# A change to a kernel

A Trainium2 kernel in raw Bass. Each change is traced through the code before it is run; then its result is given, and at the end why.

## The inputs

The reference program's inputs, by name, type and shape:

~~~text
x: float32 [16, 56, 128]
ctx_768: float32 [16, 1500, 96]
L0_attn_W_qkv: float32 [128, 384]
L0_attn_b_qkv: float32 [384]
L0_attn_W_out: float32 [128, 128]
L0_attn_b_out: float32 [128]
L0_xattn_Wq: float32 [128, 1024]
L0_xattn_Wkv: float32 [96, 2048]
L0_xattn_Wproj: float32 [1024, 128]
L0_xattn_bproj: float32 [128]
L0_ffn_gate_w: float32 [8, 128]
L0_ffn_ln_gamma: float32 [128]
L0_ffn_ln_beta: float32 [128]
L0_ffn_fc1s: float32 [8, 512, 128]
L0_ffn_b1s: float32 [8, 512]
L0_ffn_fc2s: float32 [8, 128, 512]
L0_ffn_b2s: float32 [8, 128]
~~~

## The kernel

This version passes the check below. Parts that the changes do not touch are left out, as marked.

~~~python
from contextlib import ExitStack
import concourse.bass as bass
from concourse import mybir
F32 = mybir.dt.float32
F16 = mybir.dt.float16
I32 = mybir.dt.int32
ALU = mybir.AluOpType
ACT = mybir.ActivationFunctionType
X = mybir.AxisListType.X
P = 128
EPS = 1e-5
def decoder_layer(nc, x, ctx_768, W_qkv, b_qkv, W_out, b_out, Wq, Wkv, Wproj, bproj,
                  gate_w, ln_gamma, ln_beta, fc1s, b1s, fc2s, b2s, out):
    B, N, C = x.shape
    L, E = ctx_768.shape[1:]
    H = 16
    DH = C // H
    DK = Wq.shape[1] // H
    T = B * N
    ROWS = H * N
    TILES = ROWS // P
    KP = 125
    KC = L // KP
    GROUPS = 3
    GB = KC // GROUPS
    GW = GB * KP
    NE, F = fc1s.shape[:2]
    FC = F // P
    CAP = T // NE
    TT = T // CAP
    REP = P // NE
    ROUNDS = 7
    SCALE = float(DK) ** -0.5
    ATT = float(C) ** -0.5
    HALF = T // 2
    ctx = ExitStack()
    with ctx:
        def sb(name, shape, dt=F32):
            return ctx.enter_context(nc.sbuf_tensor(name, shape, dt))
        def sem(name):
            return ctx.enter_context(nc.semaphore(name))
        bank = [ctx.enter_context(nc.psum_tensor(f"bank{i}", [P, 512], F32)) for i in range(8)]
        SC = bank[0:3]
        TP = [bank[3], bank[4], bank[3]]
        ACC = bank[5]
        MISC = bank[6:8]
        ident = sb("ident", [P, P])
        ident16 = sb("ident16", [P, P], F16)
        headmask = sb("headmask", [P, H])
# ... lines 50 to 68 left out
        U = sb("U", [E, H, C])
        first_space = ExitStack()
        def at_first(name, shape, dt=F32):
            return first_space.enter_context(nc.sbuf_tensor(name, shape, dt))
# ... lines 73 to 85 left out
        oT = oT_space.enter_context(nc.sbuf_tensor("oT", [E, B, ROWS], F32))
        early_space = ExitStack()
        def early(name, shape, dt=F32):
            return early_space.enter_context(nc.sbuf_tensor(name, shape, dt))
# ... lines 90 to 95 left out
        xT = early("xT", [C, N])
# ... lines 97 to 107 left out
        aoT = early("aoT", [C, N])
# ... lines 109 to 111 left out
        cf = [early(f"cf{i}", [KP, KC, E]) for i in range(2)]
        cs = [early(f"cs{i}", [P, 2, KC, P], F16) for i in range(2)]
# ... lines 114 to 117 left out
        pThi = [early(f"pThi{k}", [KP, GB, P], F16) for k in range(GROUPS)]
        pTlo = [early(f"pTlo{k}", [KP, GB, P], F16) for k in range(GROUPS)]
        mx3 = early("mx3", [P, GROUPS])
        nmax = early("nmax", [P, 1])
        sum3 = [early(f"sum3_{i}", [P, GROUPS]) for i in range(2)]
        den = early("den", [P, 1])
        rden = early("rden", [P, 1])
        on = early("on", [P, E])
# ... lines 126 to 129 left out
        G = sb("G", [CAP, TT, NE, CAP], F16)
# ... lines 131 to 160 left out
        GT = sb("GT", [CAP, NE, TT, CAP], F16)
# ... lines 162 to 176 left out
        ld_ctx = [sem("ld_ctx0"), sem("ld_ctx1")]
# ... lines 178 to 193 left out
        qhi_ready, qlo_ready, cs_ready = (sem(n) for n in ("qhi_ready", "qlo_ready", "cs_ready"))
        cT_ready = [sem("cT0_ready"), sem("cT1_ready")]
        pad_ready = sem("pad_ready")
        sc_full, mx_done, nmax_ready, exp_done = (sem(n) for n in ("sc_full", "mx_done", "nmax_ready", "exp_done"))
        tp_full, pThi_ready, pTlo_ready, pv_done = (sem(n) for n in ("tp_full", "pThi_ready", "pTlo_ready", "pv_done"))
        den_ready, rden_ready, on_ready, oT_full, oT_ready = (sem(n) for n in (
            "den_ready", "rden_ready", "on_ready", "oT_full", "oT_ready"))
        f_pe, f_dve, f_act, f_pool = (sem(n) for n in ("f_pe", "f_dve", "f_act", "f_pool"))
        def count(p, h, per, off):
            return p * (2 * per) + (h * per + off)
        def wait(eng, s, val):
            if isinstance(val, int) and val <= 0:
                return
            eng.wait_ge(s, val)
        USES = ["xT", "qkv", "S", "PT0", "PT1", "PV", "aoT", "y", "x1T", "q0", "q1"]
        NU = len(USES)
        READ = {"xT": (xT_ready, 1, 1), "qkv": (qkv_ready, 1, 1), "S": (es_ready, 1, 1),
                "PT0": (aT_ready, 2, 1), "PT1": (aT_ready, 2, 2), "PV": (ao_ready, 1, 1),
                "aoT": (aoT_ready, 1, 1), "y": (x1_ready, 1, 1), "x1T": (x1Tlo_ready, 1, 1),
                "q0": (qlo_ready, 2, 1), "q1": (qlo_ready, 2, 2)}
        def use_bank(name):
            return MISC[USES.index(name) % 2]
        def wait_full(eng, p, h, name):
            eng.wait_ge(misc_full, count(p, h, NU, USES.index(name) + 1))
        def wait_bank_read(eng, p, h, name):
            n = USES.index(name)
            before = n - 2 if n >= 2 else max(i for i in range(NU) if i % 2 == n)
            s, per, off = READ[USES[before]]
            wait(eng, s, count(p, h, per, off if n >= 2 else off - per))
        def batch(p, h):
            return p * 2 + h
        CONSTS = 20
        LD_SMALL = 8 * 16
        LD_LATE = 5 * 16
        LD_FFN = 2 * 16
        AGGR3 = 4 + 2 * TT
        NORM3 = AGGR3 + TT
        GATE_T = NORM3 + 2
        AGGR4 = GATE_T + 2 * TT
        NORM4 = AGGR4 + TT
        VALS = NORM4 + 5
        FLAG = [VALS + 4 * r + 3 for r in range(ROUNDS)]
        MGE = VALS + 4 * ROUNDS + 1
        MGT = MGE + 1
        V2 = MGT + 4
        SEL = V2 + 3
        G0 = SEL + 8
        YG = G0 + TT + 1
        HB = [YG + 3] + [YG + 4 + 3 * e for e in range(NE - 1)]
        OLO = [YG + 6 + 3 * e for e in range(NE - 1)] + [YG + 5 + 3 * (NE - 1)]
        OUT_READY = [OLO[-1] + 1, OLO[-1] + 2]
        PE_BEFORE_SEARCH = 9
        SEARCH_GROUPS = [3, 3, 2, 2, 2, 2, 2]
        SEARCH = [PE_BEFORE_SEARCH + r + 1 + sum(SEARCH_GROUPS[:r]) for r in range(ROUNDS)]
        VN_FULL = PE_BEFORE_SEARCH + ROUNDS + 2 * NE + 1
        MASK_FULL = VN_FULL + 2
        TOT_FULL = MASK_FULL + 3
        G_FULL = TOT_FULL + 1
        f = G_FULL + TT
        HID = [f] + [f + 1 if e == 1 else f + 3 * (e - 1) for e in range(1, NE)]
        DOWN = [f + 2] + [f + 1 + 3 * e for e in range(1, NE - 1)] + [f + 3 * (NE - 1)]
        SCAT = [f + 5 + 3 * e for e in range(NE - 2)] + [f + 3 * (NE - 1) + 1, f + 3 * (NE - 1) + 2]
# ... lines 256 to 258 left out
        def pass_wait(eng):
            eng.sem_inc(passed, 1)
        blk = ctx.enter_context(nc.Block())
        @blk.sync
        def _(sp):
            sp.dma_start(wq[:, :], Wq).then_inc(ld_wq, 16)
            sp.dma_start(wkv[:, :], Wkv).then_inc(ld_wkv, 16)
            sp.dma_start(xin[:, :, :], x.rearrange("b n c -> n b c")).then_inc(ld_x, 16)
            sp.dma_start(wqkv[:, :], W_qkv).then_inc(ld_qkv, 16)
            sp.dma_start(cf[0][:, :, :], ctx_768[0].rearrange("(p c) e -> p c e", p=KP)).then_inc(ld_ctx[0], 16)
            sp.dma_start(cf[1][:, :, :], ctx_768[1].rearrange("(p c) e -> p c e", p=KP)).then_inc(ld_ctx[1], 16)
            sp.dma_start(wproj[:, :, :], Wproj.rearrange("(a p) c -> p a c", p=P)).then_inc(ld_small, 16)
            sp.wait_ge(mu_ready, 8)
            sp.dma_start(fc1[:, :, :], fc1s.rearrange("e (f p) c -> p (e f) c", p=P)).then_inc(ld_ffn, 16)
            sp.dma_start(fc2[:, :, :], fc2s.rearrange("e c f -> c e f")).then_inc(ld_ffn, 16)
            def turn_context(s, turn):
                sp.wait_ge(cs_ready, turn)
                sp.dma_start_transpose(cT[s][:, :, :, :].rearrange("p a b k -> p (a b) k"),
                                       cs[s][:, :, :, :].rearrange("p a b k -> p (a b k)")).then_inc(cT_ready[s], 16)
            def load_context(s, b):
                sp.dma_start(cf[s][:, :, :], ctx_768[b].rearrange("(p c) e -> p c e", p=KP)).then_inc(ld_ctx[s], 16)
            with sp.Fori(1, B // 2) as p:
                for h in range(2):
                    turn_context(h, p * 4 + (2 * h - 2))
                    load_context(h, p * 2 + h)
            for h in range(2):
                turn_context(h, 2 * B - 2 + 2 * h)
            sp.wait_ge(oT_ready, B * TILES)
            for h in range(2):
                sp.dma_start(x1p[h * N:(h + 1) * N, :, :], x1[:, h::2, :]).then_inc(ld_late, 16)
            sp.dma_start(gam[:, :], ln_gamma.partition_broadcast(CAP)).then_inc(ld_late, 16)
            sp.dma_start(bet[:, :], ln_beta.partition_broadcast(CAP)).then_inc(ld_late, 16)
            sp.dma_start(b2r[:, :, :], b2s.unsqueeze(0)).then_inc(ld_late, 16)
            o = out.rearrange("b n c -> (b n) c").rearrange("(j t) c -> t j c", t=CAP)
# ... lines 293 to 297 left out
        def _(pool):
            steps = [0]
            def made(ins):
                steps[0] += 1
                ins.then_inc(const_ready, 1)
            def follows():
                pool.wait_ge(const_ready, steps[0])
# ... lines 305 to 336 left out
            def rstd(p, h, k):
                pool.wait_ge(aggr_done, count(p, h, 2, k + 1))
                pass_wait(pool)
                pool.tensor_scalar(ve[:, :], mv[:, 1:2], EPS, None, ALU.add).then_inc(eps_done, 1)
                pool.wait_ge(eps_done, count(p, h, 2, k + 1))
                pool.tensor_tensor(rs[:, :], ve[:, :], neghalf[0:N, 0:1], ALU.pow).then_inc(rstd_done, 1)
            def bc(ap, shape, axis):
                return ap.unsqueeze(axis).to_broadcast(shape)
            def mask_q(p, h):
                pool.wait_ge(qT_ready, count(p, h, 1, 1))
                pool.tensor_tensor(qblk[:, :, :], bc(qT[:, :], [C, H, N], 1), bc(headmask[:, :], [C, H, N], 2),
                                   ALU.mult).then_inc(qblk_ready, 1)
            def soften(p, h):
                pool.wait_ge(arec_scaled, count(p, h, 1, 1))
                pool.tensor_tensor(en[:, :, :], ep[:, :, :], bc(arec[:, :], [P, TILES, N], 2),
                                   ALU.mult).then_inc(en_ready, 1)
            def split_context(p, h, s):
                pool.wait_ge(ld_ctx[s], (p + 1) * 16)
                wait(pool, pv_done, count(p, h, TILES, -TILES))
                pass_wait(pool)
                pool.tensor_copy(cs[s][0:KP, 0, :, 0:E], cf[s][:, :, :]).then_inc(cs_ready, 1)
                pool.wait_ge(cs_ready, count(p, h, 2, 1))
                pool.tensor_tensor(cs[s][0:KP, 1, :, 0:E], cf[s][:, :, :], cs[s][0:KP, 0, :, 0:E],
                                   ALU.subtract).then_inc(cs_ready, 1)
            def prepare(p, h):
                rstd(p, h, 0)
                mask_q(p, h)
                soften(p, h)
                rstd(p, h, 1)
            pool.wait_ge(const_ready, CONSTS)
            pool.wait_ge(pad_ready, 2)
            split_context(0, 0, 0)
            prepare(0, 0)
            split_context(0, 1, 1)
            prepare(0, 1)
            with pool.Fori(1, B // 2) as p:
                for h in range(2):
                    split_context(p, h, h)
                    prepare(p, h)
            def f_rstd(n, after):
                pool.wait_ge(f_dve, after)
                pool.tensor_scalar(fve[:, :], fmv[:, :, 1], EPS, None, ALU.add).then_inc(f_pool, 1)
                pool.wait_ge(f_pool, n)
                pool.tensor_tensor(frs[:, :], fve[:, :], neghalf[0:CAP, :], ALU.pow).then_inc(f_pool, 1)
# ... lines 381 to 384 left out
            pool.tensor_tensor(y1[:, :, :], y1[:, :, :], gam[:, :].unsqueeze(1).to_broadcast([CAP, TT, C]),
                               ALU.mult).then_inc(f_pool, 1)
            pool.wait_ge(f_pool, 5)
            pool.tensor_tensor(y1[:, :, :], y1[:, :, :], bet[:, :].unsqueeze(1).to_broadcast([CAP, TT, C]),
# ... lines 389 to 394 left out
        def _(pe):
            def prep(name, p, h):
                m = use_bank(name)
                s = h
                wait_bank_read(pe, p, h, name)
                if name == "xT":
                    pe.wait_ge(norm_done, count(p, h, 2, 1))
                    pass_wait(pe)
                    ins = pe.transpose(m[:, 0:N], xn[:, :], ident[0:N, 0:N])
                elif name == "qkv":
                    pe.wait_ge(xT_ready, count(p, h, 1, 1))
                    pe.matmul(m[:, 0:N], wqkv[:, 0:C], xT[:, :], start=True, stop=True)
                    pe.matmul(m[:, N:2 * N], wqkv[:, C:2 * C], xT[:, :], start=True, stop=True)
                    ins = pe.matmul(m[0:N, P:2 * P], xT[:, :], wqkv[:, 2 * C:3 * C], start=True, stop=True)
                elif name == "S":
                    pe.wait_ge(qkv_ready, count(p, h, 1, 1))
                    pe.wait_ge(qblk_ready, count(p, h, 1, 1))
                    q = qblk[:, :, :].rearrange("c h n -> c (h n)")
                    for t in range(TILES):
                        ins = pe.matmul(m[:, t * N:(t + 1) * N], q[:, t * P:(t + 1) * P], kT[:, :],
                                        start=True, stop=True)
                elif name in ("PT0", "PT1"):
                    pe.wait_ge(en_ready, count(p, h, 1, 1))
                    pass_wait(pe)
                    first = 0 if name == "PT0" else 4
                    for t in range(first, min(first + 4, TILES)):
                        ins = pe.transpose(m[0:N, (t - first) * P:(t - first + 1) * P], en[:, t, :], ident[:, :])
                elif name == "PV":
                    pe.wait_ge(aT_ready, count(p, h, 2, 2))
                    pass_wait(pe)
                    for k in range(H):
                        ins = pe.matmul(m[0:N, k * DH:(k + 1) * DH], aT[:, k * N:(k + 1) * N],
                                        v[:, k * DH:(k + 1) * DH], start=True, stop=True)
                elif name == "aoT":
                    pe.wait_ge(ao_ready, count(p, h, 1, 1))
                    pass_wait(pe)
                    ins = pe.transpose(m[:, 0:N], ao[:, :], ident[0:N, 0:N])
                elif name == "y":
                    pe.wait_ge(aoT_ready, count(p, h, 1, 1))
                    pe.matmul(m[0:N, 0:C], aoT[:, :], wout[:, :], start=True, stop=False)
                    ins = pe.matmul(m[0:N, 0:C], onesrow[:, 0:N], bout[:, :], start=False, stop=True)
                elif name == "x1T":
                    pe.wait_ge(norm_done, count(p, h, 2, 2))
                    pass_wait(pe)
                    ins = pe.transpose(m[:, 0:N], xn[:, :], ident[0:N, 0:N])
                else:
                    pe.wait_ge(x1Tlo_ready, count(p, h, 1, 1))
                    first = 0 if name == "q0" else H // 2
                    for k in range(H // 2):
                        o = m[0:E, k * N:(k + 1) * N]
                        pe.matmul(o, Mhi[:, first + k, :], x1Thi[:, :], start=True, stop=False)
                        pe.matmul(o, Mhi[:, first + k, :], x1Tlo[:, :], start=False, stop=False)
                        ins = pe.matmul(o, Mlo[:, first + k, :], x1Thi[:, :], start=False, stop=True)
                ins.then_inc(misc_full, 1)
            def scores(p, h, t, k):
                if t == 0 and k == 0:
                    pe.wait_ge(qlo_ready, count(p, h, 2, 2))
                    pe.wait_ge(cT_ready[h], p * 16 + 16)
                wait(pe, exp_done, count(p, h, 3 * TILES, 3 * t + k - 2))
                rows = slice(t * P, (t + 1) * P)
                hi = cT[h][0:E, 0, GB * k:GB * k + GB, 0:KP]
                lo = cT[h][0:E, 1, GB * k:GB * k + GB, 0:KP]
                o = SC[k][:, 0:GW].rearrange("p (b k) -> p b k", k=KP)
                pe.matmul(o, qhi[h][:, rows], hi, start=True, stop=False)
                pe.matmul(o, qhi[h][:, rows], lo, start=False, stop=False)
                pe.matmul(o, qlo[h][:, rows], hi, start=False, stop=True).then_inc(sc_full, 1)
            def turn(p, h, t, k):
                pe.wait_ge(exp_done, count(p, h, 3 * TILES, 3 * t + k + 1))
                wait(pe, pTlo_ready, count(p, h, 3 * TILES, 3 * t + {0: 0, 1: -1, 2: 1}[k]))
                src = prob[(h * TILES + t) % 2]
                for j in range(GB):
                    c = (GB * k + j) * KP
                    ins = pe.transpose(TP[k][0:KP, j * P:(j + 1) * P], src[:, c:c + KP], ident[:, :])
                ins.then_inc(tp_full, 1)
            def weigh(p, h, t, k):
                if k == 0:
                    wait(pe, oT_ready, count(p, h, TILES, t))
                pe.wait_ge(pTlo_ready, count(p, h, 3 * TILES, 3 * t + k + 1))
                o = ACC[:, 0:E]
                for j in range(GB):
                    hi, lo = cs[h][0:KP, 0, GB * k + j, 0:E], cs[h][0:KP, 1, GB * k + j, 0:E]
                    pe.matmul(o, pThi[k][:, j, :], hi, start=(k == 0 and j == 0), stop=False)
                    pe.matmul(o, pThi[k][:, j, :], lo, start=False, stop=False)
                    ins = pe.matmul(o, pTlo[k][:, j, :], hi, start=False, stop=(k == GROUPS - 1 and j == GB - 1))
                if k == GROUPS - 1:
                    ins.then_inc(pv_done, 1)
            def turn_out(p, h, t):
                pe.wait_ge(on_ready, count(p, h, TILES, t))
                pe.transpose(ACC[0:E, P:2 * P], on[:, :], ident[:, :]).then_inc(oT_full, 1)
            AT = {(0, "c"): ["xT"], (1, "a"): ["qkv"], (2, "a"): ["S"], (3, "b"): ["PT0", "PT1"],
                  (3, "d"): ["PV"], (4, "a"): ["aoT"], (4, "b"): ["y"], (5, "a"): ["x1T"], (5, "b"): ["q0", "q1"]}
            def half(p, h, first=False, last=False):
                np_, nh = (p, 1) if h == 0 else (p + 1, 0)
                def prepare(t, place):
                    if not last:
                        for name in AT.get((t, place), []):
                            prep(name, np_, nh)
                for t in range(TILES):
                    nxt = (p, h, t + 1) if t < TILES - 1 else (np_, nh, 0)
                    more = not (last and t == TILES - 1)
                    turn(p, h, t, 0)
                    if more:
                        scores(*nxt, 0)
                    if not (first and t == 0):
                        turn_out(p, h, t)
                    prepare(t, "a")
                    turn(p, h, t, 1)
                    if more:
                        scores(*nxt, 1)
                        scores(*nxt, 2)
                    prepare(t, "b")
                    weigh(p, h, t, 0)
                    turn(p, h, t, 2)
                    prepare(t, "c")
                    weigh(p, h, t, 1)
                    weigh(p, h, t, 2)
                    prepare(t, "d")
            pe.wait_ge(const_ready, CONSTS)
            pe.wait_ge(ld_wq, 16)
            for g in range(2):
# ... lines 515 to 552 left out
                half(p, 1)
            half(B // 2 - 1, 0)
            half(B // 2 - 1, 1, last=True)
            turn_out(B // 2, 0, 0)
            def done(ins):
                ins.then_inc(f_pe, 1)
            pe.wait_ge(oT_ready, B * TILES)
            for g in range(2):
                for k in range(H):
# ... lines 562 to 589 left out
            def turn_weights(g):
                if g >= 2:
                    pe.wait_ge(f_act, WT0 + g - 1)
                for a in range(4):
                    if g < NE:
                        src = fc1[:, 4 * g + a, :]
                    else:
                        src = fc2[:, g - NE, a * P:(a + 1) * P]
                    ins = pe.transpose(bank[1 + g % 2][:, a * P:(a + 1) * P], src, ident[:, :])
                done(ins)
# ... lines 600 to 651 left out
            def hidden(e):
                if e == 0:
                    pe.wait_ge(f_dve, YG)
                if e >= 2:
                    pe.wait_ge(f_dve, HB[e - 2])
                for a in range(FC):
                    ins = pe.matmul(bank[5 + e % 2][:, a * CAP:(a + 1) * CAP], fc1T[:, FC * e + a, :],
                                    ygT[:, e, :], start=True, stop=True)
                done(ins)
            def down(e):
                pe.wait_ge(f_act, GELU0 + e)
                if e >= 1:
                    pe.wait_ge(f_dve, OLO[e - 1])
                o = bank[7][0:CAP, 0:C]
                for a in range(FC):
                    pe.matmul(o, hg[e % 2][:, a, :], fc2T[:, FC * e + a, :], start=(a == 0), stop=False)
                done(pe.matmul(o, onesrow[:, :], b2r[:, e, :], start=False, stop=True))
            def scatter(e):
                pe.wait_ge(f_dve, OLO[e])
                if e == 0:
                    pe.wait_ge(f_act, GT0 + TT)
                for j in range(TT):
                    for part, w in enumerate((ohi, olo)):
                        ins = pe.matmul(bank[1 + j // 4][0:CAP, (j % 4) * C:(j % 4 + 1) * C], GT[:, e, j, :],
                                        w[e % 2][:, :], start=(e == 0 and j % 4 == 0 and part == 0),
                                        stop=(e == NE - 1 and part == 1), skip_group_check=True)
                done(ins)
# ... lines 679 to 688 left out
        def _(act):
# ... lines 690 to 699 left out
            def copy(o, i):
                return act.activation(o, i, ACT.Copy)
# ... lines 702 to 718 left out
            def prep(name, p, h):
                if name == "exp":
                    act.wait_ge(es_ready, count(p, h, 1, 1))
                    act.activation(ep[:, :, :], es[:, :, :], ACT.Exp).then_inc(ep_ready, 1)
                    return
                m = use_bank(name)
                wait_full(act, p, h, name)
                if name == "xT":
                    copy(xT[:, :], m[:, 0:N]).then_inc(xT_ready, 1)
                elif name == "x1T":
                    copy(x1Thi[:, :], m[:, 0:N]).then_inc(x1Thi_ready, 1)
                elif name == "PT0":
                    copy(aT[:, 0:4 * P], m[0:N, :]).then_inc(aT_ready, 1)
                elif name == "PT1":
                    copy(aT[:, 4 * P:ROWS], m[0:N, 0:ROWS - 4 * P]).then_inc(aT_ready, 1)
                elif name == "PV":
                    copy(ao[:, :], m[0:N, 0:C]).then_inc(ao_ready, 1)
                elif name == "aoT":
                    copy(aoT[:, :], m[:, 0:N]).then_inc(aoT_ready, 1)
                else:
                    c = HALF * (name == "q1")
                    copy(qhi[h][:, c:c + HALF], m[0:E, 0:HALF]).then_inc(qhi_ready, 1)
            def expo(p, h, t):
                act.wait_ge(nmax_ready, count(p, h, TILES, t + 1))
                i = (h * TILES + t) % 2
                for k in range(GROUPS):
                    act.activation(prob[i][:, k * GW:(k + 1) * GW], SC[k][:, 0:GW], ACT.Exp, bias=nmax[:, 0:1],
                                   accum_out=sum3[i][:, k:k + 1]).then_inc(exp_done, 1)
            def take(p, h, t, k):
                act.wait_ge(tp_full, count(p, h, 3 * TILES, 3 * t + k + 1))
                copy(pThi[k][:, :, :].rearrange("p j k -> p (j k)"), TP[k][0:KP, :]).then_inc(pThi_ready, 1)
            def take_out(p, h, t, b):
                act.wait_ge(oT_full, count(p, h, TILES, t))
                copy(oT[:, b, ((t - 1) % TILES) * P:((t - 1) % TILES + 1) * P], ACC[0:E, P:2 * P]).then_inc(oT_ready, 1)
            AT = {(0, "c"): ["xT"], (2, "c"): ["exp"], (3, "b"): ["PT0", "PT1"], (3, "d"): ["PV"],
                  (4, "a"): ["aoT"], (5, "a"): ["x1T"], (5, "b"): ["q0", "q1"]}
            def half(p, h, first=False, last=False):
                np_, nh = (p, 1) if h == 0 else (p + 1, 0)
                def prepare(t, place):
                    if not last:
                        for name in AT.get((t, place), []):
                            prep(name, np_, nh)
                for t in range(TILES):
                    nxt = (p, h, t + 1) if t < TILES - 1 else (np_, nh, 0)
                    take(p, h, t, 0)
                    if not (first and t == 0):
                        take_out(p, h, t, batch(p, h) - (t == 0))
                    prepare(t, "a")
                    take(p, h, t, 1)
                    prepare(t, "b")
                    take(p, h, t, 2)
                    if not (last and t == TILES - 1):
                        expo(*nxt)
                    prepare(t, "c")
                    prepare(t, "d")
            for name in ("xT", "exp", "PT0", "PT1", "PV", "aoT", "x1T", "q0", "q1"):
                prep(name, 0, 0)
            expo(0, 0, 0)
# ... lines 777 to 784 left out
            def done(ins):
                ins.then_inc(f_act, 1)
# ... lines 787 to 810 left out
        def _(dve):
            def bc(ap, shape, axis):
                return ap.unsqueeze(axis).to_broadcast(shape)
            def stats(src, p, h, k):
                wait(dve, norm_done, count(p, h, 2, k))
                pass_wait(dve)
                dve.bn_stats(st[:, :], src).then_inc(stats_done, 1)
                dve.wait_ge(stats_done, count(p, h, 2, k + 1))
                wait(dve, rstd_done, count(p, h, 2, k))
                pass_wait(dve)
                dve.bn_aggr(mv[:, :], st[:, :]).then_inc(aggr_done, 1)
            def norm(src, p, h, k):
                dve.wait_ge(rstd_done, count(p, h, 2, k + 1))
                dve.tensor_scalar(xn[:, :], src, mv[:, 0:1], rs[:, 0:1], ALU.subtract, ALU.mult).then_inc(norm_done, 1)
            def prep(name, p, h):
                b = batch(p, h)
                m = use_bank(name) if name in USES else None
                if name in USES:
                    wait_full(dve, p, h, name)
                if name == "stats1":
                    stats(xin[:, b, :], p, h, 0)
                elif name == "norm1":
                    norm(xin[:, b, :], p, h, 0)
                elif name == "qkv":
                    dve.tensor_scalar(qT[:, :], m[:, 0:N], bq[:, 0:1], None, ALU.add).then_inc(qT_ready, 1)
                    dve.tensor_scalar(kT[:, :], m[:, N:2 * N], bk[:, 0:1], None, ALU.add)
                    dve.tensor_tensor(v[:, :], m[0:N, P:2 * P], bv[:, :], ALU.add).then_inc(qkv_ready, 1)
                elif name == "S":
                    s = m[:, 0:TILES * N].rearrange("p (t n) -> p t n", n=N)
                    dve.tensor_reduce(amax[:, :], s, X, ALU.max, negate=True).then_inc(amax_ready, 1)
                    dve.wait_ge(amax_ready, count(p, h, 1, 1))
                    dve.tensor_tensor(es[:, :, :], s, bc(amax[:, :], [P, TILES, N], 2), ALU.add).then_inc(es_ready, 1)
                elif name == "soft":
                    dve.wait_ge(ep_ready, count(p, h, 1, 1))
                    dve.tensor_reduce(asum[:, :], ep[:, :, :], X, ALU.add).then_inc(asum_ready, 1)
                    dve.wait_ge(asum_ready, count(p, h, 1, 1))
                    dve.reciprocal(arec[:, :], asum[:, :]).then_inc(arec_ready, 1)
                    dve.wait_ge(arec_ready, count(p, h, 1, 1))
                    dve.tensor_scalar(arec[:, :], arec[:, :], ATT, None, ALU.mult).then_inc(arec_scaled, 1)
                elif name == "y":
                    dve.tensor_tensor(x1[:, b, :], m[0:N, 0:C], xin[:, b, :], ALU.add).then_inc(x1_ready, 1)
                    dve.wait_ge(x1_ready, count(p, h, 1, 1))
                    stats(x1[:, b, :], p, h, 1)
                elif name == "norm2":
                    norm(x1[:, b, :], p, h, 1)
                elif name in ("q0", "q1"):
                    k = int(name == "q1")
                    dve.wait_ge(qhi_ready, count(p, h, 2, k + 1))
                    cols = slice(k * HALF, (k + 1) * HALF)
                    dve.tensor_tensor(qlo[h][:, cols], m[0:E, 0:HALF], qhi[h][:, cols],
                                      ALU.subtract).then_inc(qlo_ready, 1)
                elif name == "x1T":
                    dve.wait_ge(x1Thi_ready, count(p, h, 1, 1))
                    dve.tensor_tensor(x1Tlo[:, :], m[:, 0:N], x1Thi[:, :], ALU.subtract).then_inc(x1Tlo_ready, 1)
            def maxima(p, h, t):
                for k in range(GROUPS):
                    dve.wait_ge(sc_full, count(p, h, 3 * TILES, 3 * t + k + 1))
                    if k == 0:
                        wait(dve, nmax_ready, count(p, h, TILES, t))
                    dve.tensor_reduce(mx3[:, k:k + 1], SC[k][:, 0:GW], X, ALU.max).then_inc(mx_done, 1)
                dve.wait_ge(mx_done, count(p, h, 3 * TILES, 3 * t + 3))
                wait(dve, exp_done, count(p, h, 3 * TILES, 3 * t))
                dve.tensor_reduce(nmax[:, :], mx3[:, :], X, ALU.max, negate=True).then_inc(nmax_ready, 1)
            def take(p, h, t, k):
                dve.wait_ge(pThi_ready, count(p, h, 3 * TILES, 3 * t + k + 1))
                dve.tensor_tensor(pTlo[k][:, :, :].rearrange("p j k -> p (j k)"), TP[k][0:KP, :],
                                  pThi[k][:, :, :].rearrange("p j k -> p (j k)"),
                                  ALU.subtract).then_inc(pTlo_ready, 1)
            def normalise(p, h, t):
                i = (h * TILES + t + 1) % 2
                dve.wait_ge(exp_done, count(p, h, 3 * TILES, 3 * t))
                wait(dve, on_ready, count(p, h, TILES, t - 1))
                dve.tensor_reduce(den[:, :], sum3[i][:, :], X, ALU.add).then_inc(den_ready, 1)
                dve.wait_ge(den_ready, count(p, h, TILES, t))
                dve.reciprocal(rden[:, :], den[:, :]).then_inc(rden_ready, 1)
                dve.wait_ge(rden_ready, count(p, h, TILES, t))
                dve.wait_ge(pv_done, count(p, h, TILES, t))
                wait(dve, oT_full, count(p, h, TILES, t - 1))
                dve.tensor_scalar(on[:, :], ACC[:, 0:E], rden[:, 0:1], None, ALU.mult).then_inc(on_ready, 1)
            AT = {(0, "a"): ["stats1"], (0, "b"): ["norm1"], (1, "b"): ["qkv"], (2, "b"): ["S"], (3, "a"): ["soft"],
                  (4, "c"): ["y"], (5, "a"): ["norm2", "x1T"], (5, "b"): ["q0", "q1"]}
            def half(p, h, first=False, last=False):
                np_, nh = (p, 1) if h == 0 else (p + 1, 0)
                def prepare(t, place):
                    if not last:
                        for name in AT.get((t, place), []):
                            prep(name, np_, nh)
                for t in range(TILES):
                    nxt = (p, h, t + 1) if t < TILES - 1 else (np_, nh, 0)
                    if not (first and t == 0):
                        normalise(p, h, t)
                    take(p, h, t, 0)
                    prepare(t, "a")
                    take(p, h, t, 1)
                    if not (last and t == TILES - 1):
                        maxima(*nxt)
                    take(p, h, t, 2)
                    prepare(t, "b")
                    prepare(t, "c")
                    prepare(t, "d")
            for i in range(2):
                dve.memset(cs[i][:, :, :, :].rearrange("p a b k -> p (a b k)").bitcast(mybir.dt.uint32),
                           0).then_inc(pad_ready, 1)
            dve.wait_ge(const_ready, CONSTS)
            dve.wait_ge(ld_x, 16)
# ... lines 916 to 918 left out
            for g in range(4):
                dve.wait_ge(mu_ready, g + 1)
                heads = slice(8 * (g // 2) + g % 2, 8 * (g // 2) + 8, 2)
                dve.scalar_tensor_tensor(Mlo[:, heads, :], bank[4 + g][:, :].rearrange("p (a k) -> p a k", k=P)[:, :, 0:E],
                                         SCALE, Mhi[:, heads, :], ALU.mult, ALU.subtract).then_inc(mlo_ready, 1)
            for name in ("qkv", "S", "soft", "y", "norm2", "x1T", "q0", "q1"):
                prep(name, 0, 0)
            maxima(0, 0, 0)
            half(0, 0, first=True)
            half(0, 1)
            with dve.Fori(1, B // 2 - 1) as p:
                half(p, 0)
                half(p, 1)
            half(B // 2 - 1, 0)
            half(B // 2 - 1, 1, last=True)
            normalise(B // 2, 0, 0)
            n = [0]
            def done(ins, at=None):
                n[0] += 1
                ins.then_inc(f_dve, 1)
                assert at is None or at == n[0], (at, n[0])
            def settle():
                dve.wait_ge(f_dve, n[0])
# ... lines 942 to 950 left out
            def f_stats(src, at):
                settle()
                for j in range(TT):
                    done(dve.bn_stats(fst[:, j, :], src[:, j, :]))
                settle()
                for j in range(TT):
                    done(dve.bn_aggr(fmv[:, j, :], fst[:, j, :]), at if j == TT - 1 else None)
            def f_norm(dst, src, pool_steps, at):
                dve.wait_ge(f_pool, pool_steps)
                settle()
                for j in range(TT):
                    done(dve.tensor_scalar(dst[:, j, :], src[:, j, :], fmv[:, j, 0:1], frs[:, j:j + 1],
                                           ALU.subtract, ALU.mult), at if j == TT - 1 else None)
# ... lines 964 to 1032 left out
            def add_b1(e):
                dve.wait_ge(f_pe, HID[e])
                if e >= 2:
                    dve.wait_ge(f_act, GELU0 + e - 2)
                done(dve.tensor_tensor(hb[e % 2][:, :, :], bank[5 + e % 2][:, 0:HALF].rearrange("p (f s) -> p f s", s=CAP),
                                       bc(b1T[:, e, :], [P, FC, CAP], 2), ALU.add), HB[e])
# ... lines 1039 to 1056 left out
_INS = ['x', 'ctx_768', 'L0_attn_W_qkv', 'L0_attn_b_qkv', 'L0_attn_W_out', 'L0_attn_b_out', 'L0_xattn_Wq',
        'L0_xattn_Wkv', 'L0_xattn_Wproj', 'L0_xattn_bproj', 'L0_ffn_gate_w', 'L0_ffn_ln_gamma', 'L0_ffn_ln_beta',
        'L0_ffn_fc1s', 'L0_ffn_b1s', 'L0_ffn_fc2s', 'L0_ffn_b2s']
def kernel(**inputs):
# ... lines 1061 to 1066 left out
    for name in _INS:
        a = _np.ascontiguousarray(inputs[name])
        arrays[f"in_{name}"] = a
        args.append(nc.dram_tensor(f"in_{name}", a.shape, _mybir.dt.from_np(a.dtype), kind="ExternalInput").ap())
    shape = arrays["in_x"].shape
    args.append(nc.dram_tensor("out_0", shape, _mybir.dt.float32, kind="ExternalOutput").ap())
# ... lines 1073 to 1076 left out
~~~

## The check

Each version is built for the chip and then run in the instruction-level simulator with its race detector on. The run must end, and the outputs must be finite and agree with the reference within bounds. A version can fail by a data race, a semaphore race, a deadlock, NaN or inf, wrong values, a read of memory that it has not written, or a refusal by the build. The simulator fills memory that was never written with NaN and refuses most reads of bytes that still belong to an earlier tile.

## Change 1, to the kernel above

~~~diff
--- before.py
+++ after.py
@@ -41,9 +41,9 @@
             return ctx.enter_context(nc.semaphore(name))
         bank = [ctx.enter_context(nc.psum_tensor(f"bank{i}", [P, 512], F32)) for i in range(8)]
         SC = bank[0:3]
-        TP = [bank[3], bank[4], bank[3]]
-        ACC = bank[5]
-        MISC = bank[6:8]
+        TP = bank[3:5]
+        ACC = bank[5:7]
+        MISC = bank[7]
         ident = sb("ident", [P, P])
         ident16 = sb("ident16", [P, P], F16)
         headmask = sb("headmask", [P, H])
@@ -212,16 +212,19 @@
                 "aoT": (aoT_ready, 1, 1), "y": (x1_ready, 1, 1), "x1T": (x1Tlo_ready, 1, 1),
                 "q0": (qlo_ready, 2, 1), "q1": (qlo_ready, 2, 2)}
         def use_bank(name):
-            return MISC[USES.index(name) % 2]
+            return MISC
         def wait_full(eng, p, h, name):
             eng.wait_ge(misc_full, count(p, h, NU, USES.index(name) + 1))
         def wait_bank_read(eng, p, h, name):
             n = USES.index(name)
-            before = n - 2 if n >= 2 else max(i for i in range(NU) if i % 2 == n)
-            s, per, off = READ[USES[before]]
-            wait(eng, s, count(p, h, per, off if n >= 2 else off - per))
+            s, per, off = READ[USES[n - 1]]
+            wait(eng, s, count(p, h, per, off if n >= 1 else off - per))
         def batch(p, h):
             return p * 2 + h
+        def tp_bank(h, t, k):
+            return TP[(3 * (h * TILES + t) + k) % 2]
+        def acc_bank(h, t):
+            return ACC[(h * TILES + t) % 2]
         CONSTS = 20
         LD_SMALL = 8 * 16
         LD_LATE = 5 * 16
@@ -273,6 +276,7 @@
             sp.dma_start(fc2[:, :, :], fc2s.rearrange("e c f -> c e f")).then_inc(ld_ffn, 16)
             def turn_context(s, turn):
                 sp.wait_ge(cs_ready, turn)
+                pass_wait(sp)
                 sp.dma_start_transpose(cT[s][:, :, :, :].rearrange("p a b k -> p (a b) k"),
                                        cs[s][:, :, :, :].rearrange("p a b k -> p (a b k)")).then_inc(cT_ready[s], 16)
             def load_context(s, b):
@@ -350,28 +354,33 @@
                 pool.wait_ge(arec_scaled, count(p, h, 1, 1))
                 pool.tensor_tensor(en[:, :, :], ep[:, :, :], bc(arec[:, :], [P, TILES, N], 2),
                                    ALU.mult).then_inc(en_ready, 1)
-            def split_context(p, h, s):
-                pool.wait_ge(ld_ctx[s], (p + 1) * 16)
+            def split_high(p, h):
+                pool.wait_ge(ld_ctx[h], (p + 1) * 16)
                 wait(pool, pv_done, count(p, h, TILES, -TILES))
                 pass_wait(pool)
-                pool.tensor_copy(cs[s][0:KP, 0, :, 0:E], cf[s][:, :, :]).then_inc(cs_ready, 1)
+                pool.tensor_copy(cs[h][0:KP, 0, :, 0:E], cf[h][:, :, :]).then_inc(cs_ready, 1)
+            def split_low(p, h):
                 pool.wait_ge(cs_ready, count(p, h, 2, 1))
-                pool.tensor_tensor(cs[s][0:KP, 1, :, 0:E], cf[s][:, :, :], cs[s][0:KP, 0, :, 0:E],
+                pool.tensor_tensor(cs[h][0:KP, 1, :, 0:E], cf[h][:, :, :], cs[h][0:KP, 0, :, 0:E],
                                    ALU.subtract).then_inc(cs_ready, 1)
-            def prepare(p, h):
+            def prepare(p, h, first=False):
                 rstd(p, h, 0)
+                if first:
+                    pool.wait_ge(pad_ready, 2)
+                    split_high(p, h)
+                    split_low(p, h)
                 mask_q(p, h)
+                if not first:
+                    split_high(p, h)
                 soften(p, h)
+                if not first:
+                    split_low(p, h)
                 rstd(p, h, 1)
             pool.wait_ge(const_ready, CONSTS)
-            pool.wait_ge(pad_ready, 2)
-            split_context(0, 0, 0)
-            prepare(0, 0)
-            split_context(0, 1, 1)
+            prepare(0, 0, first=True)
             prepare(0, 1)
             with pool.Fori(1, B // 2) as p:
                 for h in range(2):
-                    split_context(p, h, h)
                     prepare(p, h)
             def f_rstd(n, after):
                 pool.wait_ge(f_dve, after)
@@ -460,19 +469,20 @@
                 pe.matmul(o, qlo[h][:, rows], hi, start=False, stop=True).then_inc(sc_full, 1)
             def turn(p, h, t, k):
                 pe.wait_ge(exp_done, count(p, h, 3 * TILES, 3 * t + k + 1))
-                wait(pe, pTlo_ready, count(p, h, 3 * TILES, 3 * t + {0: 0, 1: -1, 2: 1}[k]))
+                wait(pe, pTlo_ready, count(p, h, 3 * TILES, 3 * t + k - 1))
                 src = prob[(h * TILES + t) % 2]
                 for j in range(GB):
                     c = (GB * k + j) * KP
-                    ins = pe.transpose(TP[k][0:KP, j * P:(j + 1) * P], src[:, c:c + KP], ident[:, :])
+                    ins = pe.transpose(tp_bank(h, t, k)[0:KP, j * P:(j + 1) * P], src[:, c:c + KP], ident[:, :])
                 ins.then_inc(tp_full, 1)
             def weigh(p, h, t, k):
+                s = h if t >= 0 else 1 - h
                 if k == 0:
-                    wait(pe, oT_ready, count(p, h, TILES, t))
+                    wait(pe, oT_ready, count(p, h, TILES, t - 1))
                 pe.wait_ge(pTlo_ready, count(p, h, 3 * TILES, 3 * t + k + 1))
-                o = ACC[:, 0:E]
+                o = acc_bank(h, t)[:, 0:E]
                 for j in range(GB):
-                    hi, lo = cs[h][0:KP, 0, GB * k + j, 0:E], cs[h][0:KP, 1, GB * k + j, 0:E]
+                    hi, lo = cs[s][0:KP, 0, GB * k + j, 0:E], cs[s][0:KP, 1, GB * k + j, 0:E]
                     pe.matmul(o, pThi[k][:, j, :], hi, start=(k == 0 and j == 0), stop=False)
                     pe.matmul(o, pThi[k][:, j, :], lo, start=False, stop=False)
                     ins = pe.matmul(o, pTlo[k][:, j, :], hi, start=False, stop=(k == GROUPS - 1 and j == GB - 1))
@@ -480,9 +490,10 @@
                     ins.then_inc(pv_done, 1)
             def turn_out(p, h, t):
                 pe.wait_ge(on_ready, count(p, h, TILES, t))
-                pe.transpose(ACC[0:E, P:2 * P], on[:, :], ident[:, :]).then_inc(oT_full, 1)
-            AT = {(0, "c"): ["xT"], (1, "a"): ["qkv"], (2, "a"): ["S"], (3, "b"): ["PT0", "PT1"],
-                  (3, "d"): ["PV"], (4, "a"): ["aoT"], (4, "b"): ["y"], (5, "a"): ["x1T"], (5, "b"): ["q0", "q1"]}
+                pe.transpose(acc_bank(h, t - 1)[0:E, P:2 * P], on[:, :], ident[:, :]).then_inc(oT_full, 1)
+            AT = {(0, "a"): ["xT"], (0, "c"): ["qkv"], (1, "c"): ["S"], (2, "c"): ["PT0"], (3, "a"): ["PT1"],
+                  (3, "b"): ["PV"], (3, "c"): ["aoT"], (4, "a"): ["y"], (4, "c"): ["x1T"], (5, "b"): ["q0"],
+                  (5, "c"): ["q1"]}
             def half(p, h, first=False, last=False):
                 np_, nh = (p, 1) if h == 0 else (p + 1, 0)
                 def prepare(t, place):
@@ -491,24 +502,27 @@
                             prep(name, np_, nh)
                 for t in range(TILES):
                     nxt = (p, h, t + 1) if t < TILES - 1 else (np_, nh, 0)
+                    before = not (first and t == 0)
                     more = not (last and t == TILES - 1)
-                    turn(p, h, t, 0)
                     if more:
                         scores(*nxt, 0)
-                    if not (first and t == 0):
-                        turn_out(p, h, t)
+                    turn(p, h, t, 0)
+                    if before:
+                        weigh(p, h, t - 1, 1)
                     prepare(t, "a")
-                    turn(p, h, t, 1)
                     if more:
                         scores(*nxt, 1)
+                    turn(p, h, t, 1)
+                    if before:
+                        weigh(p, h, t - 1, 2)
+                    prepare(t, "b")
+                    if more:
                         scores(*nxt, 2)
-                    prepare(t, "b")
+                    turn(p, h, t, 2)
                     weigh(p, h, t, 0)
-                    turn(p, h, t, 2)
+                    if before:
+                        turn_out(p, h, t)
                     prepare(t, "c")
-                    weigh(p, h, t, 1)
-                    weigh(p, h, t, 2)
-                    prepare(t, "d")
             pe.wait_ge(const_ready, CONSTS)
             pe.wait_ge(ld_wq, 16)
             for g in range(2):
@@ -553,6 +567,8 @@
                 half(p, 1)
             half(B // 2 - 1, 0)
             half(B // 2 - 1, 1, last=True)
+            weigh(B // 2, 0, -1, 1)
+            weigh(B // 2, 0, -1, 2)
             turn_out(B // 2, 0, 0)
             def done(ins):
                 ins.then_inc(f_pe, 1)
@@ -746,12 +762,12 @@
                                    accum_out=sum3[i][:, k:k + 1]).then_inc(exp_done, 1)
             def take(p, h, t, k):
                 act.wait_ge(tp_full, count(p, h, 3 * TILES, 3 * t + k + 1))
-                copy(pThi[k][:, :, :].rearrange("p j k -> p (j k)"), TP[k][0:KP, :]).then_inc(pThi_ready, 1)
+                copy(pThi[k][:, :, :].rearrange("p j k -> p (j k)"), tp_bank(h, t, k)[0:KP, :]).then_inc(pThi_ready, 1)
             def take_out(p, h, t, b):
                 act.wait_ge(oT_full, count(p, h, TILES, t))
-                copy(oT[:, b, ((t - 1) % TILES) * P:((t - 1) % TILES + 1) * P], ACC[0:E, P:2 * P]).then_inc(oT_ready, 1)
-            AT = {(0, "c"): ["xT"], (2, "c"): ["exp"], (3, "b"): ["PT0", "PT1"], (3, "d"): ["PV"],
-                  (4, "a"): ["aoT"], (5, "a"): ["x1T"], (5, "b"): ["q0", "q1"]}
+                copy(oT[:, b, ((t - 1) % TILES) * P:((t - 1) % TILES + 1) * P], acc_bank(h, t - 1)[0:E, P:2 * P]).then_inc(oT_ready, 1)
+            AT = {(0, "a"): ["xT"], (1, "c"): ["exp"], (2, "c"): ["PT0"], (3, "a"): ["PT1"],
+                  (3, "b"): ["PV"], (3, "c"): ["aoT"], (4, "c"): ["x1T"], (5, "b"): ["q0"], (5, "c"): ["q1"]}
             def half(p, h, first=False, last=False):
                 np_, nh = (p, 1) if h == 0 else (p + 1, 0)
                 def prepare(t, place):
@@ -761,16 +777,15 @@
                 for t in range(TILES):
                     nxt = (p, h, t + 1) if t < TILES - 1 else (np_, nh, 0)
                     take(p, h, t, 0)
-                    if not (first and t == 0):
-                        take_out(p, h, t, batch(p, h) - (t == 0))
                     prepare(t, "a")
                     take(p, h, t, 1)
                     prepare(t, "b")
                     take(p, h, t, 2)
                     if not (last and t == TILES - 1):
                         expo(*nxt)
+                    if not (first and t == 0):
+                        take_out(p, h, t, batch(p, h) - (t == 0))
                     prepare(t, "c")
-                    prepare(t, "d")
             for name in ("xT", "exp", "PT0", "PT1", "PV", "aoT", "x1T", "q0", "q1"):
                 prep(name, 0, 0)
             expo(0, 0, 0)
@@ -862,52 +877,68 @@
                 elif name == "x1T":
                     dve.wait_ge(x1Thi_ready, count(p, h, 1, 1))
                     dve.tensor_tensor(x1Tlo[:, :], m[:, 0:N], x1Thi[:, :], ALU.subtract).then_inc(x1Tlo_ready, 1)
+            def maximum(p, h, t, k):
+                dve.wait_ge(sc_full, count(p, h, 3 * TILES, 3 * t + k + 1))
+                if k == 0:
+                    wait(dve, nmax_ready, count(p, h, TILES, t))
+                dve.tensor_reduce(mx3[:, k:k + 1], SC[k][:, 0:GW], X, ALU.max).then_inc(mx_done, 1)
             def maxima(p, h, t):
-                for k in range(GROUPS):
-                    dve.wait_ge(sc_full, count(p, h, 3 * TILES, 3 * t + k + 1))
-                    if k == 0:
-                        wait(dve, nmax_ready, count(p, h, TILES, t))
-                    dve.tensor_reduce(mx3[:, k:k + 1], SC[k][:, 0:GW], X, ALU.max).then_inc(mx_done, 1)
                 dve.wait_ge(mx_done, count(p, h, 3 * TILES, 3 * t + 3))
                 wait(dve, exp_done, count(p, h, 3 * TILES, 3 * t))
                 dve.tensor_reduce(nmax[:, :], mx3[:, :], X, ALU.max, negate=True).then_inc(nmax_ready, 1)
             def take(p, h, t, k):
                 dve.wait_ge(pThi_ready, count(p, h, 3 * TILES, 3 * t + k + 1))
-                dve.tensor_tensor(pTlo[k][:, :, :].rearrange("p j k -> p (j k)"), TP[k][0:KP, :],
+                dve.tensor_tensor(pTlo[k][:, :, :].rearrange("p j k -> p (j k)"), tp_bank(h, t, k)[0:KP, :],
                                   pThi[k][:, :, :].rearrange("p j k -> p (j k)"),
                                   ALU.subtract).then_inc(pTlo_ready, 1)
+            def denominators(p, h, t):
+                dve.wait_ge(exp_done, count(p, h, 3 * TILES, 3 * t))
+                wait(dve, rden_ready, count(p, h, TILES, t - 1))
+                dve.tensor_reduce(den[:, :], sum3[(h * TILES + t - 1) % 2][:, :], X, ALU.add).then_inc(den_ready, 1)
+            def invert(p, h, t):
+                dve.wait_ge(den_ready, count(p, h, TILES, t))
+                wait(dve, on_ready, count(p, h, TILES, t - 1))
+                dve.reciprocal(rden[:, :], den[:, :]).then_inc(rden_ready, 1)
             def normalise(p, h, t):
-                i = (h * TILES + t + 1) % 2
-                dve.wait_ge(exp_done, count(p, h, 3 * TILES, 3 * t))
-                wait(dve, on_ready, count(p, h, TILES, t - 1))
-                dve.tensor_reduce(den[:, :], sum3[i][:, :], X, ALU.add).then_inc(den_ready, 1)
-                dve.wait_ge(den_ready, count(p, h, TILES, t))
-                dve.reciprocal(rden[:, :], den[:, :]).then_inc(rden_ready, 1)
                 dve.wait_ge(rden_ready, count(p, h, TILES, t))
                 dve.wait_ge(pv_done, count(p, h, TILES, t))
                 wait(dve, oT_full, count(p, h, TILES, t - 1))
-                dve.tensor_scalar(on[:, :], ACC[:, 0:E], rden[:, 0:1], None, ALU.mult).then_inc(on_ready, 1)
-            AT = {(0, "a"): ["stats1"], (0, "b"): ["norm1"], (1, "b"): ["qkv"], (2, "b"): ["S"], (3, "a"): ["soft"],
-                  (4, "c"): ["y"], (5, "a"): ["norm2", "x1T"], (5, "b"): ["q0", "q1"]}
-            def half(p, h, first=False, last=False):
+                dve.tensor_scalar(on[:, :], acc_bank(h, t - 1)[:, 0:E], rden[:, 0:1], None,
+                                  ALU.mult).then_inc(on_ready, 1)
+            AT = {(0, "b"): ["qkv"], (1, "b"): ["S"], (2, "a"): ["soft"], (4, "a"): ["y"], (4, "b"): ["norm2"],
+                  (5, "a"): ["x1T"], (5, "b"): ["q0"], (5, "c"): ["q1"]}
+            AT_EARLY = {(6, "b"): ["stats1"], (6, "c"): ["norm1"]}
+            def half(p, h, first=False, last=False, early=True):
                 np_, nh = (p, 1) if h == 0 else (p + 1, 0)
                 def prepare(t, place):
                     if not last:
                         for name in AT.get((t, place), []):
                             prep(name, np_, nh)
+                        for name in AT_EARLY.get((t, place), []) if early else []:
+                            prep(name, p + 1, h)
                 for t in range(TILES):
                     nxt = (p, h, t + 1) if t < TILES - 1 else (np_, nh, 0)
-                    if not (first and t == 0):
+                    before = not (first and t == 0)
+                    more = not (last and t == TILES - 1)
+                    if more:
+                        maximum(*nxt, 0)
+                    take(p, h, t, 0)
+                    if before:
+                        denominators(p, h, t)
+                    prepare(t, "a")
+                    if more:
+                        maximum(*nxt, 1)
+                    if before:
+                        invert(p, h, t)
+                    if more:
+                        maximum(*nxt, 2)
+                        maxima(*nxt)
+                    if before:
                         normalise(p, h, t)
-                    take(p, h, t, 0)
-                    prepare(t, "a")
                     take(p, h, t, 1)
-                    if not (last and t == TILES - 1):
-                        maxima(*nxt)
+                    prepare(t, "b")
                     take(p, h, t, 2)
-                    prepare(t, "b")
                     prepare(t, "c")
-                    prepare(t, "d")
             for i in range(2):
                 dve.memset(cs[i][:, :, :, :].rearrange("p a b k -> p (a b k)").bitcast(mybir.dt.uint32),
                            0).then_inc(pad_ready, 1)
@@ -923,14 +954,20 @@
                                          SCALE, Mhi[:, heads, :], ALU.mult, ALU.subtract).then_inc(mlo_ready, 1)
             for name in ("qkv", "S", "soft", "y", "norm2", "x1T", "q0", "q1"):
                 prep(name, 0, 0)
+            for k in range(GROUPS):
+                maximum(0, 0, 0, k)
             maxima(0, 0, 0)
+            prep("stats1", 0, 1)
+            prep("norm1", 0, 1)
             half(0, 0, first=True)
             half(0, 1)
             with dve.Fori(1, B // 2 - 1) as p:
                 half(p, 0)
                 half(p, 1)
-            half(B // 2 - 1, 0)
+            half(B // 2 - 1, 0, early=False)
             half(B // 2 - 1, 1, last=True)
+            denominators(B // 2, 0, 0)
+            invert(B // 2, 0, 0)
             normalise(B // 2, 0, 0)
             n = [0]
             def done(ins, at=None):
~~~

### Trace

1. The diff, in order.
 - Banks: TP becomes banks 3 and 4, ACC banks 5 and 6, MISC bank 7 alone. `tp_bank` and `acc_bank` alternate by parity.
 - `wait_bank_read` looks one use back.
 - SP gains `pass_wait(sp)` before the transposing DMA.
 - Pool: `split_context` becomes `split_high`/`split_low`, placed inside `prepare`.
 - PE: new wait counts in `turn` and `weigh`; weigh groups 1 and 2 move one tile later; new AT table; two weighs after the last half.
 - ACT: banks, AT, and `take_out` after `expo`.
 - DVE: `maximum`, `denominators`, `invert` split out; AT, AT_EARLY; new prologue and tail.

2. Sizes. `HALF = T // 2` must hold `H // 2` heads of N columns, so T = 16N and B = 16. AT_EARLY uses t = 6 and PT1 covers tiles from 4, consistent with TILES = 7 (N = 56). Four transposes fill a 512-column bank, so GB = 4, GW = 500, KC = 12.

3. Do the parities continue over halves and pairs? A pair has 14 tiles and 42 groups, both even. `acc_bank(1,-1)` is index 6, bank 5, as tile (0,6). `acc_bank(0,-1)` is -1 % 2 = 1, bank 6, as tile 13 of the previous pair. `sum3[(h * TILES + t - 1) % 2]` equals the old index. They continue.

4. TP reuse. Group g = 3t+k takes the bank of g-2, whose last reader raises pTlo_ready to g-1; the wait is `3 * t + k - 1`. At tile 0 the values are -1, 0, 1. Since ACT's `take` precedes DVE's through pThi_ready, both readers are covered.

5. ACC reuse. `weigh(t,0)` overwrites the bank of tile t-2, whose output is transposed by `turn_out(t-1)` and copied with oT_ready t-1. The wait is exactly t-1; for half 1, tile 0, it is 6. `normalise(t)` reads the other bank after pv_done t, and `turn_out(t)` writes there only after on_ready t. The open accumulation of tile t is in the other bank, so the transpose cannot clear its bits.

6. Can ACT overwrite pThi before the delayed weigh reads it? `take(t,1)` waits for `turn(t,1)`, issued after `weigh(t-1,1)`; `take(t,2)` for `turn(t,2)`, after `weigh(t-1,2)`; `take(t,0)` for `turn(t,0)`, after `weigh(t-1,0)` of the previous trip. The Trainium skill's TensorE page states that matmuls start and complete in program order, so tp_full covers those reads. DVE's older read of pThi is covered by turn's pTlo wait.

7. Which cs does a delayed weigh use? For t = -1, `s = 1 - h`, the previous half's buffer. Pool's overwrite for (1,0) waits for pv_done 7, raised by `weigh(0,1,-1,2)`. The pTlo wait at (8,0,-1,1) is 336-3+2 = 335, the second group of the last tile. Both are right.

8. Context loading. cs_ready reaches 2 after (0,0), 4 after (0,1), 6 after (1,0). SP's turns ask 2, 4, 6 and finally 30, 32, which equals two increments times 16 batches. The reload of cf follows the even count, so split_low has read cf. `split_low` waits for the odd count and only Pool increments. The memset is covered by `pad_ready` 2 before the first split; the second split is later on the same queue. SP's extra increment goes to `passed`, for which no wait is printed.

9. MISC with one bank. For xT, `USES[-1]` is q1 and `off - per` is 0: all earlier qlo. Each other use waits on its predecessor's last reader: xT_ready, qkv_ready, es_ready, aT_ready 1 and 2, ao_ready, aoT_ready, x1_ready, x1Tlo_ready, qlo_ready 1. Where ACT and DVE both read, the named semaphore is the later, DVE one.

10. Does the new order block? Trip t on DVE: scores(t+1,0) needs exp of t; take(t,0) needs turn(t,0). `maximum(nxt,2)` needs PE past turn(t,1) and weigh(t-1,2), which need pTlo 3t, given by the previous trip. normalise then has pv_done t. turn(t,2) and weigh(t,0) need 3t+1, given by take(t,0), and turn_out needs normalise, already done. No cycle for the tile pipeline.

11. The preparations, across queues. DVE waits for qkv at (0,b) while PE issues it at (0,c): the PE items between need only take(0,0) and normalise, so DVE may wait. S at (1,b) against (1,c) is alike. exp at (1,c) precedes soft at (2,a); soften precedes PT0 at (2,c). PT1, PV and aoT alternate PE then ACT at (3,a), (3,b), (3,c). y at (4,a) follows; norm2 at (4,b) feeds x1T at (4,c); DVE's x1T at (5,a) feeds q0 at (5,b); its qlo lets q1 go at (5,c). Scores of the next half, at t = 6, find qlo complete. Pool's split inside prepare needs pv_done 7 and loaded data, both available by tile 0 of the half.

12. Early statistics. Half (0,0) prepares (0,1), then stats1 of (1,0) at (6,b); its norm_done count is 4, both norms of two batches. Pool's next rstd is that same batch. The xn overwrite at (6,c) follows q1 on DVE, whose misc_full postdates PE's transpose x1T. Loop trip p = 6 reaches batch 15; `early=False` stops batch 16.

13. DVE small buffers. den waits rden_ready t-1, rden waits on_ready t-1, on waits oT_full t-1. sum3 is rewritten by expo(t+1), which needs nmax from `maxima`, issued after `invert` waited for den_ready t. mx3[0] waits for the previous nmax; nmax waits for exp_done.

14. Prologue. xT of the first batch now writes bank 7, which holds a weight product DVE reads for Mlo; earlier it wrote bank 6, also read there. The PE wait is in left-out lines (partly left out: kernel). The printed lines show no fault. The ACT tail's last take_out is also left out, its signature unchanged.

15. Forecast. The riskiest new access is the accumulation in an alternating ACC bank with groups 1 and 2 a tile late; it is closed by `wait(pe, oT_ready, count(p, h, TILES, t - 1))` and by turn(t,k) preceding each pThi rewrite. No printed line yields a race or a cycle, so a pass is expected, with the unseen prologue wait on bank 7 as remaining risk.

Verdict before the run: it passes the check (chance of passing: 79 in 100).

### Result

The version passed the check.

## Why change 1 passed

A near version failed with a data race:

~~~text
PsumBankConflict: PSUM bank conflict (core 0): DVE READ(bank5) and the earlier PE WRITE(bank5) both use PSUM bank 5, partitions 0-31, and nothing orders them: the earlier instruction is PE instruction #245 and engine DVE is only synchronized with PE instructions through #229.
Prior Instruction I-576 :  PE Matmult out=[dt.float32@bank5_set+128:[[512, 128], [1, 96]]] in=[dt.float16@cs0_set+384:[[3072, 125], [1, 96]], dt.float16@pTlo0_set+384:[[512, 125], [1, 128]]] start_tensor_calc=False stop_tensor_calc=False tile_size=(128, 128) tile_position=(0, 0) 
[cut]
~~~

From that version to this one (the hunks that bear on the fault; 2 others are left out):

~~~diff
--- before.py
+++ after.py
@@ -43,6 +43,6 @@
         SC = bank[0:3]
         TP = bank[3:5]
-        ACC = bank[5]
-        MISC = bank[6:8]
+        ACC = bank[5:7]
+        MISC = bank[7]
         ident = sb("ident", [P, P])
         ident16 = sb("ident16", [P, P], F16)
@@ -213,20 +213,17 @@
                 "q0": (qlo_ready, 2, 1), "q1": (qlo_ready, 2, 2)}
         def use_bank(name):
-            return MISC[USES.index(name) % 2]
+            return MISC
         def wait_full(eng, p, h, name):
             eng.wait_ge(misc_full, count(p, h, NU, USES.index(name) + 1))
         def wait_bank_read(eng, p, h, name):
             n = USES.index(name)
-            before = n - 2 if n >= 2 else max(i for i in range(NU) if i % 2 == n)
-            s, per, off = READ[USES[before]]
-            wait(eng, s, count(p, h, per, off if n >= 2 else off - per))
+            s, per, off = READ[USES[n - 1]]
+            wait(eng, s, count(p, h, per, off if n >= 1 else off - per))
         def batch(p, h):
             return p * 2 + h
         def tp_bank(h, t, k):
             return TP[(3 * (h * TILES + t) + k) % 2]
-        def acc_cols(h, t):
-            i = (h * TILES + t) % 2
-            return slice(i * P, i * P + E)
-        ACC_T = slice(2 * P, 3 * P)
+        def acc_bank(h, t):
+            return ACC[(h * TILES + t) % 2]
         CONSTS = 20
         LD_SMALL = 8 * 16
@@ -482,7 +479,7 @@
                 s = h if t >= 0 else 1 - h
                 if k == 0:
-                    wait(pe, on_ready, count(p, h, TILES, t - 1))
+                    wait(pe, oT_ready, count(p, h, TILES, t - 1))
                 pe.wait_ge(pTlo_ready, count(p, h, 3 * TILES, 3 * t + k + 1))
-                o = ACC[:, acc_cols(h, t)]
+                o = acc_bank(h, t)[:, 0:E]
                 for j in range(GB):
                     hi, lo = cs[s][0:KP, 0, GB * k + j, 0:E], cs[s][0:KP, 1, GB * k + j, 0:E]
@@ -907,8 +904,8 @@
                 dve.wait_ge(pv_done, count(p, h, TILES, t))
                 wait(dve, oT_full, count(p, h, TILES, t - 1))
-                dve.tensor_scalar(on[:, :], ACC[:, acc_cols(h, t - 1)], rden[:, 0:1], None,
+                dve.tensor_scalar(on[:, :], acc_bank(h, t - 1)[:, 0:E], rden[:, 0:1], None,
                                   ALU.mult).then_inc(on_ready, 1)
             AT = {(0, "b"): ["qkv"], (1, "b"): ["S"], (2, "a"): ["soft"], (4, "a"): ["y"], (4, "b"): ["norm2"],
-                  (5, "a"): ["x1T"], (5, "c"): ["q0", "q1"]}
+                  (5, "a"): ["x1T"], (5, "b"): ["q0"], (5, "c"): ["q1"]}
             AT_EARLY = {(6, "b"): ["stats1"], (6, "c"): ["norm1"]}
             def half(p, h, first=False, last=False, early=True):
~~~

The easiest place to break was the accumulator. `weigh(t, 0)` now runs while DVE may still be in `normalise` for the previous tile. `acc_bank` keeps them apart: tile t accumulates in bank 5 or 6 by parity, while `normalise(p, h, t)` reads `acc_bank(h, t - 1)`. The bank is reused two tiles later, behind `wait(pe, oT_ready, count(p, h, TILES, t - 1))`. That wait implies the earlier normalise, transpose and ACT copy are done.

The near version had one `ACC = bank[5]` and alternated only columns through `acc_cols`. Its wait, `wait(pe, on_ready, count(p, h, TILES, t - 1))`, leaves `weigh(t, 0)` unordered with `normalise(t)`. The message fits: the PE write goes to `bank5_set+128`, the odd tile's columns, from `cs0_set+384` and `pTlo0_set+384`, which is group 0, j = 3. The DVE instruction is cut off; it is likely the read of tile 0 in `normalise` at t = 1.

The deciding rule comes from the message and the PSUM skill page: unordered accesses by two engines to one bank and the same partitions conflict, even at disjoint columns. On a chip the page says `PSUM_COLLISION`; not run.

The trace in hindsight. The forecast was right. Step 5 decided it: it put `normalise(t)` and `weigh(t,0)` in different banks and tied reuse to `oT_ready` t-1. Recounted: pv_done 7 and pTlo 335 in step 7, cs_ready 30 and 32 in step 8, norm_done 4 and batch 15 in step 12. Step 2's N = 56 and TILES = 7 are fixed by the printed shape of x, [16, 56, 128]; with TILES = 8 the parities would stay even too. The message's stride 3072 confirms KC = 12. Step 14 rested on left-out lines for the first write to bank 7; the pass settles that doubt for the simulator only.

To carry over. When accumulation of the next tile is overlapped with another engine's read of the previous one, check that the two use different PSUM banks, or at least different 32-partition quadrants, since separate columns on the same partitions of one bank do not suffice. Then check that the wait before a bank's reuse covers its last reader.
